# A change to a kernel

A Trainium2 kernel in raw Bass. Each change is traced through the code before it is run; then its result is given, and at the end why.

## The inputs

From the reference program:

~~~python
kernel_name = 'mk_gnn_preln_d4_gnn_r64_d0ae34'
~~~

The reference program's inputs, by name, type and shape:

~~~text
x: float32 [50000, 64]
src: int32 [25000]
dst: int32 [25000]
edge_attr_32: float32 [25000, 32]
edge_type_32: int32 [25000]
L0_gnn_w_m1: float32 [160, 128]
L0_gnn_b_m1: float32 [128]
L0_gnn_w_m2: float32 [128, 128]
L0_gnn_b_m2: float32 [128]
L0_gnn_w_u1: float32 [192, 128]
L0_gnn_b_u1: float32 [128]
L0_gnn_w_u2: float32 [128, 64]
L0_gnn_b_u2: float32 [64]
L1_gnn_basis: float32 [30, 64, 64]
L1_gnn_coeff: float32 [32, 30]
L1_gnn_self_weight: float32 [64, 64]
L1_gnn_bias: float32 [64]
L3_gnn_W: float32 [64, 64]
L3_gnn_b: float32 [64]
L3_gnn_gamma: float32 [64]
L3_gnn_beta: float32 [64]
~~~

## The kernel

This version passes the check below. Parts that the changes do not touch are left out, as marked.

~~~python
from contextlib import ExitStack
import concourse.bass as bass
from concourse import mybir
from concourse.alu_op_type import AluOpType as ALU
ACT = mybir.ActivationFunctionType
F32 = mybir.dt.float32
BF16 = mybir.dt.bfloat16
I32 = mybir.dt.int32
AX = mybir.AxisListType
P = 128
NODES = 50000
EDGES = 25000
D = 64
# ... lines 14 to 17 left out
TG = 4
GS = TG * P
EG = -(-EDGES // GS)
SLOTS = EG * GS
ET = SLOTS // P
PAD = SLOTS - EDGES
ROWS = ET // 2
FAR = 65536
NP = 125
NPP = NODES // NP
NG = 8
DG = NPP // NG
HALF = NG // 2 * NP
SUM_ROWS = -(-(NODES + GS) // P) * P
CLEAR = SUM_ROWS // P * (D + 1) // 25
TINY = 1e-30
LN_EPS = 1e-5
COUNT_CHUNK = SLOTS // 7
class Group:
# ... lines 37 to 46 left out
    def half(self):
# ... lines 48 to 51 left out
    def within(self, count):
        return not isinstance(self.pair, int) or 0 <= self.off < count
    def from_first(self):
        return not isinstance(self.pair, int) or self.off >= 1
    def from_second(self):
        return not isinstance(self.pair, int) or self.off >= 2
def rounds(eng, groups, skew, step):
    first = (skew + 3) // 2 * 2
    last = groups // 2 * 2
    for r in range(first):
        step(Group(0, r))
    with eng.Fori(first // 2, last // 2) as pair:
        step(Group(pair, 0))
        step(Group(pair, 1))
    for r in range(last, groups + skew):
        step(Group(0, r))
def center_rows(vec, done, n, rows, total, centered):
    vec.tensor_reduce(total, rows, AX.X, ALU.add).then_inc(done, 1)
    vec.wait_ge(done, n + 1)
    vec.scalar_tensor_tensor(out=centered, in0=rows, scalar=float(D),
                             in1=total.unsqueeze(2).to_broadcast(list(centered.shape)),
                             op0=ALU.mult, op1=ALU.subtract).then_inc(done, 1)
def scale_rows(vec, done, centered, inverse, out, relu=True):
    scale = inverse.unsqueeze(2).to_broadcast(list(out.shape))
    if relu:
        vec.scalar_tensor_tensor(out=out, in0=centered, scalar=0.0, in1=scale,
                                 op0=ALU.max, op1=ALU.mult).then_inc(done, 1)
# ... lines 79 to 82 left out
def build(nc, x, src, dst, attr, etype, w_m1, b_m1, w_m2, b_m2, w_u1, b_u1, w_u2, b_u2,
# ... lines 84 to 102 left out
    k.x2_table = nc.dram_tensor("x2_table", [NODES, D], F32)
    k.sum_table = nc.dram_tensor("sum_table", [SUM_ROWS, D + 1], F32)
    with ExitStack() as ctx:
        def sb(name, shape, dt=F32, stack=ctx):
            return stack.enter_context(nc.sbuf_tensor(name, shape, dt))
        def sem(name, stack=ctx):
            return stack.enter_context(nc.semaphore(name))
        def pair_of_sems(name, stack=ctx):
            return [sem(name + "0", stack), sem(name + "1", stack)]
        k.sb, k.sem, k.pair_of_sems = sb, sem, pair_of_sems
        k.bank = [ctx.enter_context(nc.psum_tensor(f"bank{i}", [P, 512], F32)) for i in range(8)]
        k.slots = sb("slots", [P, 2 * ET * D])
        k.x_dst = k.slots[:, 0:ET * D].rearrange("p (t d) -> p t d", d=D)
        k.x_src = k.slots[:, ET * D:2 * ET * D].rearrange("p (t d) -> p t d", d=D)
        k.same = sb("same", [P, SLOTS], BF16)
# ... lines 118 to 124 stand in the diff
        k.ones_row = sb("ones_row", [1, P])
        k.eps_col = sb("eps_col", [P, 1])
# ... lines 127 to 141 left out
        k.gamma_b = sb("gamma_b", [P, D])
        k.beta_b = sb("beta_b", [P, D])
# ... lines 144 to 150 left out
def prepare(nc, k):
    with ExitStack() as ctx:
        def sb(name, shape, dt=F32):
            return k.sb(name, shape, dt, ctx)
        def sem(name):
            return k.sem(name, ctx)
# ... lines 157 to 196 left out
        copied = sem("copied")
# ... lines 198 to 224 left out
        with nc.Block() as block:
            @block.sync
            def _(sp):
# ... lines 228 to 300 left out
            def _(pool):
# ... lines 302 to 322 left out
            def _(pe):
                pe.wait_ge(coeff_in, 32)
                for c in range(8):
                    if c >= 4:
                        pe.wait_ge(rel_copied, c - 3)
                    pe.matmul(k.bank[c % 4][0:RELS, :], coeff[:, :], basis_t[:, c * 512:(c + 1) * 512],
                              start=True, stop=True).then_inc(rel_mm, 1)
                pe.wait_ge(order_v, 5)
                pe.matmul(k.bank[4][0:1, 0:1], falls_sum[:, :], ones_col[0:ROWS, :],
                          start=True, stop=True).then_inc(falls_added, 1)
                pe.wait_ge(consts, 5)
                pe.wait_ge(arrays_v, 10)
                for n, a in enumerate((src_in, gath, scat)):
                    for c in range(2):
                        pe.transpose(k.bank[5 + n][:, c * ROWS:(c + 1) * ROWS], a[:, c, :],
                                     k.ident[0:ROWS, 0:ROWS]).then_inc(turned, 1)
                for c in range(2):
                    pe.transpose(k.bank[5][:, (2 + c) * ROWS:(3 + c) * ROWS], srcf[:, c, :],
                                 k.ident[0:ROWS, 0:ROWS]).then_inc(turned, 1)
            @block.scalar
            def _(act):
                for c in range(8):
                    act.wait_ge(rel_mm, c + 1)
                    act.activation(rel[:, c * 512:(c + 1) * 512], k.bank[c % 4][0:RELS, :], ACT.Copy).then_inc(rel_copied, 1)
            @block.vector
            def _(vec):
# ... lines 349 to 374 left out
                with vec.If(unsorted > 0):
# ... lines 376 to 379 left out
                    with vec.Fori(0, ET) as t:
# ... lines 381 to 401 left out
                        vec.tensor_reduce(rank[:, :], counts[:, :], AX.X, ALU.add).then_inc(rank_v, 1)
# ... lines 403 to 413 left out
                vec.tensor_scalar(gath[:, :, :], cur[:, :, :], float(NODES - 1), None, ALU.min).then_inc(arrays_v, 1)
                vec.tensor_scalar(src_in[:, :, :], srcf[:, :, :], float(NODES - 1), None, ALU.min).then_inc(arrays_v, 1)
                vec.wait_ge(arrays_v, 9)
                vec.scalar_tensor_tensor(out=scat[:, :, :], in0=nxt[:, :, :], scalar=float(FAR), in1=cur[:, :, :],
                                         op0=ALU.mult, op1=ALU.add).then_inc(arrays_v, 1)
                vec.wait_ge(turned, 8)
                for n, a in enumerate((k.src_idx, k.dst_idx, k.last_idx)):
                    vec.tensor_copy(a[:, :], k.bank[5 + n][:, 0:ET]).then_inc(idx_ready, 1)
                vec.tensor_copy(k.src_key[:, :], k.bank[5][:, ET:2 * ET]).then_inc(idx_ready, 1)
                vec.wait_ge(idx_ready, 6)
def stage_index(pool, copied, g, ring, idx):
# ... lines 425 to 433 stand in the diff
    pool.sem_inc(settled, 1)
    for to, table, idx, ring in reads:
        stage_index(pool, copied, g, ring, idx)
    pool.wait_ge(copied, (g.n + 1) * len(reads))
    pool.sem_inc(settled, 1)
# ... lines 439 to 445 stand in the diff
    stage_index(pool, copied, g, ring, idx)
    pool.wait_ge(copied, g.n + 1)
# ... lines 448 to 454 stand in the diff
            return k.sb(name, [shape[0], 2] + shape[1:], dt, ctx)
        def sem(name):
            return k.sem(name, ctx)
        rows = two("rows", [NP, NG, D])
        cen0 = two("cen0", [NP, NG, D])
        res0 = two("res0", [NP, NG, D])
# ... lines 461 to 467 stand in the diff
        inverse = k.sb("inverse", [NP, 2, NG], F32, ctx)
        h0t = k.sb("h0t", [P, HALF], F32, ctx)
        h1t = k.sb("h1t", [P, HALF], F32, ctx)
        ut = k.sb("ut", [H, 2, HALF], F32, ctx)
        src_ring = k.sb("src_ring", [P, 2, TG], I32, ctx)
        dst_ring = k.sb("dst_ring", [P, 2, TG], I32, ctx)
        xs_ring = k.sb("xs_ring", [P, 2, TG, D], F32, ctx)
        xd_ring = k.sb("xd_ring", [P, 2, TG, D], F32, ctx)
        x_in = k.pair_of_sems("x_in", ctx)
        ln0, ln1, added2 = sem("ln0"), sem("ln1"), sem("added2")
# ... lines 478 to 483 left out
        pe_wait = sem("pe_wait")
        x1_out = k.pair_of_sems("x1_out", ctx)
        x2_out = k.pair_of_sems("x2_out", ctx)
        gathered = k.pair_of_sems("gathered", ctx)
        kept = k.pair_of_sems("kept", ctx)
        idx_copied = sem("idx_copied")
        pool_wait = sem("pool_wait")
        def nodes(a, g):
            return a.rearrange("(p j) d -> p j d", p=NP)[:, bass.ds(g.n * NG, NG), :]
        with nc.Block() as block:
            @block.sync
            def _(sp):
                def step(r):
                    g = r
                    if g.within(DG):
                        if g.from_second():
                            sp.wait_ge(ln0, (g - 2).n * 5 + 5)
                        sp.dma_start(rows[:, g.buf], nodes(k.x, g)).then_inc(x_in[g.buf], 16)
                    g = r - 2
                    if g.within(EG):
                        sp.wait_ge(gathered[g.buf], (g.half + 1) * (2 * TG * 16))
                        sp.dma_start(k.x_src[:, bass.ds(g.n * TG, TG), :], xs_ring[:, g.buf]).then_inc(kept[g.buf], 16)
                        sp.dma_start(k.x_dst[:, bass.ds(g.n * TG, TG), :], xd_ring[:, g.buf]).then_inc(kept[g.buf], 16)
                    g = r - 3
                    if g.within(DG):
                        sp.wait_ge(ln1, g.n * 5 + 1)
# ... lines 510 to 522 stand in the diff
                stage_index(pool, idx_copied, Group(0, 0), src_ring, k.src_idx)
                stage_index(pool, idx_copied, Group(0, 0), dst_ring, k.dst_idx)
                def gather(r, j):
                    for ring, index in ((xs_ring, src_ring), (xd_ring, dst_ring)):
                        gather_rows(pool, ring[:, r.buf, j, :], k.x, index[:, r.buf, j:j + 1]).then_inc(gathered[r.buf], 16)
                def step(r):
                    if r.from_second():
                        pool.wait_ge(kept[r.buf], r.half * 32)
                    pool.wait_ge(idx_copied, r.n * 2 + 2)
                    pool.sem_inc(pool_wait, 1)
                    gather(r, 0)
                    gather(r, 1)
                    if (r + 1).within(EG):
                        if r.from_first():
                            pool.wait_ge(gathered[(r + 1).buf], (r + 1).half * (2 * TG * 16))
                            pool.sem_inc(pool_wait, 1)
                        stage_index(pool, idx_copied, r + 1, src_ring, k.src_idx)
                        stage_index(pool, idx_copied, r + 1, dst_ring, k.dst_idx)
                    gather(r, 2)
                    gather(r, 3)
                rounds(pool, EG, 0, step)
            @block.vector
            def _(vec):
                def step(r):
                    g = r
                    if g.within(DG):
                        vec.wait_ge(x_in[g.buf], (g.half + 1) * 16)
                        if g.from_second():
                            vec.wait_ge(t0_done, (g - 2).n + 1)
                        center_rows(vec, ln0, g.n * 5, rows[:, g.buf], sums[:, 0, :], cen0[:, g.buf])
                    g = r - 4
# ... lines 554 to 565 stand in the diff
                        if g.from_second():
                            vec.wait_ge(x1_out[g.buf], g.half * 16)
                        vec.tensor_tensor(res1[:, g.buf], res0[:, g.buf],
                                          k.bank[6][0:NP, :].rearrange("p (j d) -> p j d", d=D), ALU.add).then_inc(ln1, 1)
                        vec.wait_ge(ln1, g.n * 5 + 1)
                        if g.from_second():
                            vec.wait_ge(t1_done, (g - 2).n + 1)
                        center_rows(vec, ln1, g.n * 5 + 1, res1[:, g.buf], sums[:, 1, :], cen1[:, g.buf])
                    live = [m for m in range(2) if (r - 2 * m).within(DG)]
                    if not live:
                        return
                    for m, ln, done in ((0, ln0, sq0_done), (1, ln1, sq1_done)):
                        if m in live:
                            vec.wait_ge(done, (r - 2 * m).n + 1)
                            vec.tensor_reduce(roots[:, m, :], squares[:, m], AX.X, ALU.add).then_inc(ln, 1)
                    vec.wait_ge(rooted, r.n + 1)
                    vec.reciprocal(inverse[:, live[0]:live[-1] + 1, :], roots[:, live[0]:live[-1] + 1, :]).then_inc(inverted, 1)
# ... lines 583 to 587 left out
                    if g.within(DG):
                        scale_rows(vec, ln0, cen0[:, g.buf], inverse[:, 0, :], cen0[:, g.buf])
                        vec.wait_ge(ln0, g.n * 5 + 4)
                        vec.tensor_tensor(res0[:, g.buf], rows[:, g.buf], cen0[:, g.buf], ALU.add).then_inc(ln0, 1)
                rounds(vec, DG, 4, step)
            @block.scalar
            def _(act):
# ... lines 595 to 633 left out
            def _(pe):
# ... lines 635 to 643 left out
                def step(r):
                    g = r - 1
                    if g.within(DG):
# ... lines 647 to 649 left out
                        pe.sem_inc(pe_wait, 1)
                        turn(g, cen0, 0, t0_done)
                    g = r - 3
                    if g.within(DG):
# ... lines 654 to 656 left out
                        pe.sem_inc(pe_wait, 1)
                        turn(g, cen1, 2, t1_done)
                    g = r - 1
                    if g.within(DG):
                        pe.wait_ge(h0t_done, g.n + 1)
                        for c in range(2):
                            if g.from_first():
                                pe.wait_ge(ut_done, g.n * 2 + c - 1)
                            pe.matmul(k.bank[4 + c][:, 0:HALF], k.wu1x[c * D:(c + 1) * D, :], h0t[c * D:(c + 1) * D, :],
                                      start=True, stop=True).then_inc(u1_done, 1)
                    g = r - 3
# ... lines 668 to 674 stand in the diff
                                           start=False, stop=True, skip_group_check=True)
                        mm.then_inc(self_done, 1)
                    g = r - 1
                    if g.within(DG):
                        pe.wait_ge(ut_done, g.n * 2 + 2)
                        if g.from_first():
                            pe.wait_ge(ln1, g.n * 5 - 4)
                        bias_first(6, k.bu2_row[:, :])
                        for j in range(NG):
                            at = j // 2 * NP
# ... lines 685 to 688 left out
def layer0(nc, k):
    with ExitStack() as ctx:
        def sb(name, shape, dt=F32):
            return k.sb(name, shape, dt, ctx)
        def sem(name):
            return k.sem(name, ctx)
# ... lines 695 to 699 left out
        stats = sb("l0_stats", [P, 3 * TG])
# ... lines 701 to 711 left out
        last_ring = sb("l0_last_ring", [P, 2, TG], I32)
        zeros = sb("l0_zeros", [P, CLEAR])
        attr_in = k.pair_of_sems("l0_attr_in", ctx)
        ln0, ln1 = sem("l0_ln0"), sem("l0_ln1")
# ... lines 716 to 723 left out
        pe_wait, pool_wait, idx_copied = sem("l0_pe_wait"), sem("l0_pool_wait"), sem("l0_idx_copied")
        scattered = k.pair_of_sems("l0_scattered", ctx)
        zeroed, cleared = sem("l0_zeroed"), sem("l0_cleared")
        sum_flat = k.sum_table[:, :].rearrange("n d -> (n d)").rearrange("(c p f) -> c p f", p=P, f=CLEAR)
        def x_dst(g):
            return k.x_dst[:, bass.ds(g.n * TG, TG), :]
        def x_src(g):
            return k.x_src[:, bass.ds(g.n * TG, TG), :]
        def spans(r):
            return (0 if r.within(EG) else 2 * TG), (3 * TG if (r - 3).within(EG) else 2 * TG)
        with nc.Block() as block:
            @block.sync
            def _(sp):
                def step(r):
                    if r.from_second():
                        sp.wait_ge(turned, (r - 2).n + 1)
                    sp.dma_start(attr[:, r.buf], k.attr_s[bass.ds(r.n * GS, GS), :].rearrange("(t p) c -> p t c", p=P)
                                 ).then_inc(attr_in[r.buf], 16)
                sp.wait_ge(zeroed, 1)
                for c in range(sum_flat.shape[0]):
                    sp.dma_start(sum_flat[c], zeros[:, :]).then_inc(cleared, 16)
                rounds(sp, EG, 0, step)
                sp.wait_ge(cleared, sum_flat.shape[0] * 16)
            @block.gpsimd
            def _(pool):
                def step(g):
                    scatter_group(pool, g, x1, ln1, g.n * 5 + 1, k.x1_table, k.last_idx, last_ring,
                                  idx_copied, scattered, pool_wait)
                rounds(pool, EG, 0, step)
                for b in range(2):
                    pool.wait_ge(scattered[b], (EG + 1 - b) // 2 * TG * 16)
            @block.vector
            def _(vec):
# ... lines 757 to 821 left out
            def _(act):
# ... lines 823 to 873 left out
            def _(pe):
# ... lines 875 to 940 left out
def layer1(nc, k):
    with ExitStack() as ctx:
        def sb(name, shape, dt=F32):
            return k.sb(name, shape, dt, ctx)
        def sem(name):
            return k.sem(name, ctx)
# ... lines 947 to 954 left out
        stats = sb("l1_stats", [P, TG])
# ... lines 956 to 963 left out
        x2 = sb("l1_x2", [P, 2, TG, D])
        src_ring = sb("l1_src_ring", [P, 2, TG], I32)
        last_ring = sb("l1_last_ring", [P, 2, TG], I32)
        wrel_in, types_in = sem("l1_wrel_in"), k.pair_of_sems("l1_types_in", ctx)
        gathered, scattered = k.pair_of_sems("l1_gathered", ctx), k.pair_of_sems("l1_scattered", ctx)
# ... lines 969 to 972 left out
        pe_wait, pool_wait = sem("l1_pe_wait"), sem("l1_pool_wait")
        src_copied, last_copied = sem("l1_src_copied"), sem("l1_last_copied")
        with nc.Block() as block:
            @block.sync
            def _(sp):
                sp.dma_start(wrel[:, :, :], k.rel_rows[:, :].rearrange("(k r) (i o) -> (r i) k o", r=2, o=D)).then_inc(wrel_in, 16)
                def step(r):
                    if r.from_second():
                        sp.wait_ge(z_made, (r - 1).n * PAIRS)
                    sp.dma_start(types[:, r.buf, :], k.type_row[bass.ds(r.n * GS, GS)].partition_broadcast(P)
                                 ).then_inc(types_in[r.buf], 16)
                rounds(sp, EG, 0, step)
            @block.gpsimd
            def _(pool):
                def step(r):
                    g = r
                    if g.within(EG):
                        if g.from_second():
                            pool.wait_ge(ln, (g - 2).n * 5 + 2)
                        gather_group(pool, g, ((xs[:, g.buf], k.x1_table, k.src_idx, src_ring),),
                                     src_copied, gathered, pool_wait)
                    g = r - 4
                    if g.within(EG):
                        scatter_group(pool, g, x2, updated, g.n * 5 + 5, k.x2_table, k.last_idx, last_ring,
                                      last_copied, scattered, pool_wait)
                rounds(pool, EG, 4, step)
                for b in range(2):
                    pool.wait_ge(scattered[b], (EG + 1 - b) // 2 * TG * 16)
            @block.vector
            def _(vec):
# ... lines 1003 to 1065 left out
            def _(act):
# ... lines 1067 to 1087 left out
            def _(pe):
# ... lines 1089 to 1124 left out
def layer2(nc, k):
    with ExitStack() as ctx:
        def sb(name, shape, dt=F32):
            return k.sb(name, shape, dt, ctx)
        def sem(name):
            return k.sem(name, ctx)
        SIDES = 2 * TG
        xx = sb("l2_xx", [P, 2, TG, 2, D])
# ... lines 1133 to 1135 left out
        stats = sb("l2_stats", [P, SIDES])
# ... lines 1137 to 1149 left out
        before = sb("l2_before", [P, TG])
        away = sb("l2_away", [P, TG])
        drop_i = sb("l2_drop_i", [P, TG], I32)
        drop = sb("l2_drop", [P, TG])
        sums = sb("l2_sums", [P, 2, TG, D + 1])
        src_ring = sb("l2_src_ring", [P, 2, TG], I32)
        dst_ring = sb("l2_dst_ring", [P, 2, TG], I32)
        add_ring = sb("l2_add_ring", [P, 2, TG], I32)
        gathered, kept, key_in = (k.pair_of_sems("l2_" + n, ctx) for n in ("gathered", "kept", "key_in"))
        ln, dots, packed = sem("l2_ln"), sem("l2_dots"), sem("l2_packed")
        sq_done, h_sq_done = sem("l2_sq_done"), sem("l2_h_sq_done")
        rooted, normed, inverted, exped = sem("l2_rooted"), sem("l2_normed"), sem("l2_inverted"), sem("l2_exped")
# ... lines 1162 to 1168 stand in the diff
            @block.sync
            def _(sp):
                def step(r):
                    g = r
                    if g.within(EG):
                        if g.from_second():
                            sp.wait_ge(packed, (g - 1).n * PACK)
                        sp.dma_start(key_row[:, g.buf, :], k.src_row[bass.ds(g.n * GS, GS)].partition_broadcast(P)
                                     ).then_inc(key_in[g.buf], 16)
                    g = r - 1
# ... lines 1179 to 1188 stand in the diff
                pool.iota(drop_i[:, :], pattern=[[P, TG]], base=NODES, channel_multiplier=1).then_inc(consts, 1)
                pool.wait_ge(consts, 2)
                pool.affine_select(out=earlier[:, :, :], in_=earlier[:, :, :], compare_op=ALU.is_gt, fill=0.0,
                                   base=0, pattern=[[P, TG], [-1, GS]], channel_multiplier=1).then_inc(consts, 1)
                def step(r):
                    g = r
# ... lines 1195 to 1201 stand in the diff
                    g = r - 3
                    if g.within(EG):
                        pool.wait_ge(sums_out, g.n + 1)
                        pool.wait_ge(indexed, g.n + 1)
                        if g.from_first():
                            pool.wait_ge(added, g.n * (TG * 16))
                        pool.sem_inc(pool_wait, 1)
                        for t in range(TG):
                            pool.indirect_dma_start(
                                k.sum_table[:, :], bass.IndirectOffsetOnAxis(ap=add_ring[:, g.buf, t:t + 1], axis=0),
                                sums[:, g.buf, t, :], None, compute_op=ALU.add).then_inc(added, 16)
# ... lines 1213 to 1215 left out
            def _(vec):
                vec.wait_ge(consts, 3)
                vec.tensor_copy(drop[:, :], drop_i[:, :]).then_inc(consts, 1)
                def step(r):
                    g = r - 2
                    if g.within(EG):
# ... lines 1222 to 1224 left out
                        vec.tensor_tensor(v[:, :, 0:D], h[:, g.buf, :, 1, :], e[:, g.buf, :].unsqueeze(2).to_broadcast([P, TG, D]),
                                          ALU.mult).then_inc(packed, 1)
                        vec.tensor_copy(v[:, :, D], e[:, g.buf, :]).then_inc(packed, 1)
                        vec.wait_ge(key_in[g.buf], (g.half + 1) * 16)
                        key = k.src_key[:, bass.ds(g.n * TG, TG)]
                        vec.tensor_copy(away[:, :], key).then_inc(packed, 1)
                        vec.wait_ge(packed, g.n * PACK + 3)
                        for t in range(TG):
                            vec.tensor_scalar(equal[:, t, :], key_row[:, g.buf, :], away[:, t:t + 1], None,
                                              ALU.is_equal).then_inc(packed, 1)
                        for t in range(TG):
                            vec.wait_ge(packed, g.n * PACK + 4 + t)
                            vec.scalar_tensor_tensor(out=junk[:, t, :], in0=equal[:, t, :], scalar=1.0, in1=earlier[:, t, :],
                                                     op0=ALU.mult, op1=ALU.mult, accum_out=before[:, t:t + 1]).then_inc(packed, 1)
# ... lines 1239 to 1250 stand in the diff
                    g = r
                    if g.within(EG):
                        vec.wait_ge(gathered[g.buf], (g.half + 1) * (2 * TG * 16))
                        center_rows(vec, ln, g.n * 4, sides(xx, g), stats[:, :], sides(h, g))
                    g = r - 1
                    if g.within(EG):
                        vec.tensor_tensor(prod[:, :, :], h[:, g.buf, :, 0, :], h[:, g.buf, :, 1, :], ALU.mult).then_inc(dots, 1)
                        vec.wait_ge(dots, g.n * 7 + 1)
                        vec.tensor_reduce(dot[:, :], prod[:, :, :], AX.X, ALU.add).then_inc(dots, 1)
                    g = r
                    if g.within(EG):
                        vec.wait_ge(sq_done, g.n + 1)
                        vec.tensor_reduce(roots[:, :], squares[:, :, :], AX.X, ALU.add).then_inc(ln, 1)
                    g = r - 1
                    if g.within(EG):
                        vec.wait_ge(h_sq_done, g.n + 1)
                        vec.tensor_reduce(norms[:, :, :].rearrange("p t s -> p (t s)"), h_squares[:, :, :], AX.X, ALU.add).then_inc(dots, 1)
# ... lines 1268 to 1287 left out
            def _(act):
                def step(r):
# ... lines 1290 to 1312 left out
                    if g.within(EG):
                        act.wait_ge(dots, g.n * 7 + 7)
                        if g.from_second():
                            act.wait_ge(packed, (g - 1).n * PACK)
# ... lines 1317 to 1319 left out
            def _(pe):
                def step(g):
                    pe.wait_ge(packed, g.n * PACK + 3 + TG)
                    if g.from_first():
                        pe.wait_ge(sums_out, g.n)
                    pe.sem_inc(pe_wait, 1)
                    for t in range(TG):
                        for u in range(TG):
                            mm = pe.matmul(k.bank[0][:, t * (D + 1):(t + 1) * (D + 1)], equal[:, u, t * P:(t + 1) * P],
                                           v[:, u, :], start=u == 0, stop=u == TG - 1)
                    mm.then_inc(summed, 1)
                rounds(pe, EG, 0, step)
def layer3(nc, k):
    with ExitStack() as ctx:
        def sb(name, shape, dt=F32):
# ... lines 1335 to 1345 stand in the diff
        roots = sb("l3_roots", [P, 2, TG])
        inverse = sb("l3_inverse", [P, 2, TG])
        ht = sb("l3_ht", [D, GS])
        msg = sb("l3_msg", [D, 2, GS])
        agg = sb("l3_agg", [D, 2, GS])
        deg = sb("l3_deg", [P, TG])
# ... lines 1352 to 1417 stand in the diff
                        if g.from_second():
                            vec.wait_ge(rows_done, (g - 2).n + 1)
                        if g.from_first():
                            vec.wait_ge(scanned, g.n)
                        vec.tensor_tensor_scan(agg[:, g.buf, :], k.same[0:D, bass.ds(g.n * GS, GS)], msg[:, g.buf, :],
                                               agg[:, (g - 1).buf, GS - 1:GS] if g.from_first() else 0.0,
# ... lines 1424 to 1430 stand in the diff
                        vec.reciprocal(deg[:, :], deg[:, :]).then_inc(lnb, 1)
                        vec.wait_ge(lnb, n + 2)
                        vec.wait_ge(rows_done, g.n + 1)
                        vec.scalar_tensor_tensor(out=mean[:, :, :], in0=sums, scalar=0.0,
                                                 in1=deg[:, :].unsqueeze(2).to_broadcast([P, TG, D]),
                                                 op0=ALU.max, op1=ALU.mult).then_inc(lnb, 1)
                        vec.wait_ge(lnb, n + 3)
                        center_rows(vec, lnb, n + 3, mean[:, :, :], stats[:, 1, :], y[:, :, :])
# ... lines 1439 to 1441 left out
                    for m, g, ln, done in ((0, r, lna, sqa_done), (1, r - 3, lnb, sqb_done)):
                        if g.within(EG):
                            vec.wait_ge(done, g.n + 1)
                            vec.tensor_reduce(roots[:, m, :], squares[:, m], AX.X, ALU.add).then_inc(ln, 1)
                    vec.wait_ge(rooted, r.n + 1)
                    vec.reciprocal(inverse[:, lo:hi, :], roots[:, lo:hi, :]).then_inc(inverted, 1)
                    vec.wait_ge(inverted, r.n + 1)
                    g = r
                    if g.within(EG):
# ... lines 1451 to 1484 stand in the diff
                        act.wait_ge(turned, g.n + 1)
                        if g.from_first():
# ... lines 1487 to 1489 left out
                        if g.from_second():
                            act.wait_ge(scanned, (g - 2).n + 1)
                        act.activation(msg[:, g.buf, :], k.bank[1][0:D, :], ACT.Identity, bias=k.b3c[:, 0:1]).then_inc(msg_done, 1)
                rounds(act, EG, 3, step)
            @block.tensor
            def _(pe):
# ... lines 1496 to 1502 stand in the diff
                        for t in range(TG):
                            mm = pe.transpose(k.bank[0][0:D, t * P:(t + 1) * P], h[:, g.buf, t, :], k.ident[:, :])
                        mm.then_inc(turned, 1)
                    g = r - 2
# ... lines 1507 to 1513 stand in the diff
                        mm.then_inc(rows_done, 1)
                    g = r
                    if g.within(EG):
                        pe.wait_ge(ht_done, g.n + 1)
                        if g.from_first():
                            pe.wait_ge(msg_done, g.n)
                        pe.sem_inc(pe_wait, 1)
                        pe.matmul(k.bank[1][0:D, :], k.w3[:, :], ht[:, :], start=True, stop=True).then_inc(m_done, 1)
                rounds(pe, EG, 2, step)
def write_last(nc, k):
    with ExitStack() as ctx:
        rows = k.sb("out_rows", [P, 2, TG, D], F32, ctx)
        last_ring = k.sb("out_last_ring", [P, 2, TG], I32, ctx)
        copied, idx_copied, pool_wait, act_wait = (
            k.sem("out_" + n, ctx) for n in ("copied", "idx_copied", "pool_wait", "act_wait"))
        scattered = k.pair_of_sems("out_scattered", ctx)
        with nc.Block() as block:
            @block.scalar
            def _(act):
                def step(g):
                    if g.from_second():
                        act.wait_ge(scattered[g.buf], g.half * (TG * 16))
                        act.sem_inc(act_wait, 1)
                    act.activation(rows[:, g.buf], k.x_dst[:, bass.ds(g.n * TG, TG), :], ACT.Copy).then_inc(copied, 1)
                rounds(act, EG, 0, step)
# ... lines 1539 to 1545 stand in the diff
_INS = ["x", "src", "dst", "edge_attr_32", "edge_type_32", "L0_gnn_w_m1", "L0_gnn_b_m1", "L0_gnn_w_m2",
        "L0_gnn_b_m2", "L0_gnn_w_u1", "L0_gnn_b_u1", "L0_gnn_w_u2", "L0_gnn_b_u2", "L1_gnn_basis",
# ... lines 1548 to 1566 left out
~~~

## The check

Each version is built for the chip and then run in the instruction-level simulator with its race detector on. The run must end, and the outputs must be finite and agree with the reference within bounds. A version can fail by a data race, a semaphore race, a deadlock, NaN or inf, wrong values, a read of memory that it has not written, or a refusal by the build. The simulator fills memory that was never written with NaN and refuses most reads of bytes that still belong to an earlier tile.

## Change 1, to the kernel above

~~~diff
--- before.py
+++ after.py
@@ -118,7 +118,6 @@
         k.src_idx = sb("src_idx", [P, ET], I32)
         k.dst_idx = sb("dst_idx", [P, ET], I32)
         k.last_idx = sb("last_idx", [P, ET], I32)
-        k.first_idx = sb("first_idx", [P, ET], I32)
         k.src_key = sb("src_key", [P, ET])
         k.degree = sb("degree", [P, ET])
         k.ident = sb("ident", [P, P])
@@ -425,9 +424,9 @@
     pool.tensor_copy(ring[:, g.buf, :], idx[:, bass.ds(g.n * TG, TG)]).then_inc(copied, 1)
 def gather_rows(pool, to, table, index):
     return pool.indirect_dma_start(to, None, table[:, :], bass.IndirectOffsetOnAxis(ap=index, axis=0))
-def scatter_rows(pool, table, frm, index):
+def scatter_rows(pool, table, frm, index, **how):
     return pool.indirect_dma_start(table[:, :], bass.IndirectOffsetOnAxis(ap=index, axis=0), frm, None,
-                                   bounds_check=NODES - 1, oob_is_err=False)
+                                   bounds_check=NODES - 1, oob_is_err=False, **how)
 def gather_group(pool, g, reads, copied, gathered, settled):
     if g.from_second():
         pool.wait_ge(gathered[g.buf], g.half * (len(reads) * TG * 16))
@@ -439,7 +438,7 @@
     for t in range(TG):
         for to, table, idx, ring in reads:
             gather_rows(pool, to[:, t], table, ring[:, g.buf, t:t + 1]).then_inc(gathered[g.buf], 16)
-def scatter_group(pool, g, rows, ready, count, table, idx, ring, copied, scattered, settled):
+def scatter_group(pool, g, rows, ready, count, table, idx, ring, copied, scattered, settled, **how):
     if g.from_second():
         pool.wait_ge(scattered[g.buf], g.half * (TG * 16))
     pool.sem_inc(settled, 1)
@@ -448,7 +447,7 @@
     pool.wait_ge(ready, count)
     pool.sem_inc(settled, 1)
     for t in range(TG):
-        scatter_rows(pool, table, rows[:, g.buf, t, :], ring[:, g.buf, t:t + 1]).then_inc(scattered[g.buf], 16)
+        scatter_rows(pool, table, rows[:, g.buf, t, :], ring[:, g.buf, t:t + 1], **how).then_inc(scattered[g.buf], 16)
 def dense(nc, k):
     with ExitStack() as ctx:
         def two(name, shape, dt=F32):
@@ -461,7 +460,6 @@
         cen1 = two("cen1", [NP, NG, D])
         res1 = two("res1", [NP, NG, D])
         res2 = two("res2", [NP, NG, D])
-        outs = two("outs", [NP, NG, D])
         squares = k.sb("squares", [NP, 2, NG, D], F32, ctx)
         sums = k.sb("sums", [NP, 2, NG], F32, ctx)
         roots = k.sb("roots", [NP, 2, NG], F32, ctx)
@@ -510,13 +508,12 @@
                         sp.dma_start(nodes(k.x1_table, g), res1[:, g.buf]).then_inc(x1_out[g.buf], 16)
                     g = r - 5
                     if g.within(DG):
-                        sp.wait_ge(added2, g.n * 2 + 2)
+                        sp.wait_ge(added2, g.n + 1)
                         sp.dma_start(nodes(k.x2_table, g), res2[:, g.buf]).then_inc(x2_out[g.buf], 16)
-                        sp.dma_start(nodes(k.out, g), outs[:, g.buf]).then_inc(x2_out[g.buf], 16)
                 rounds(sp, DG, 5, step)
                 for b in range(2):
                     sp.wait_ge(x1_out[b], (DG + 1 - b) // 2 * 16)
-                    sp.wait_ge(x2_out[b], (DG + 1 - b) // 2 * 32)
+                    sp.wait_ge(x2_out[b], (DG + 1 - b) // 2 * 16)
                     sp.wait_ge(kept[b], (EG + 1 - b) // 2 * 32)
             @block.gpsimd
             def _(pool):
@@ -554,12 +551,9 @@
                     if g.within(DG):
                         vec.wait_ge(self_done, g.n + 1)
                         if g.from_second():
-                            vec.wait_ge(x2_out[g.buf], g.half * 32)
+                            vec.wait_ge(x2_out[g.buf], g.half * 16)
                         vec.tensor_tensor(res2[:, g.buf], res1[:, g.buf],
                                           k.bank[7][0:NP, :].rearrange("p (j d) -> p j d", d=D), ALU.add).then_inc(added2, 1)
-                        vec.wait_ge(added2, g.n * 2 + 1)
-                        vec.tensor_tensor(outs[:, g.buf], res2[:, g.buf],
-                                          k.beta_b[0:NP, :].unsqueeze(1).to_broadcast([NP, NG, D]), ALU.add).then_inc(added2, 1)
                     g = r - 2
                     if g.within(DG):
                         vec.wait_ge(u2_done, g.n + 1)
@@ -668,7 +662,7 @@
                     if g.within(DG):
                         pe.wait_ge(h1t_done, g.n + 1)
                         if g.from_first():
-                            pe.wait_ge(added2, g.n * 2 - 1)
+                            pe.wait_ge(added2, g.n)
                         bias_first(7, k.brel_row[:, :])
                         for j in range(NG // 2):
                             mm = pe.matmul(k.bank[7][0:NP, j * P:(j + 1) * P], h1t[:, j * NP:(j + 1) * NP], k.wself[:, :],
@@ -1162,7 +1156,7 @@
         summed, sums_out, added = sem("l2_summed"), sem("l2_sums_out"), sem("l2_added")
         consts, indexed = sem("l2_consts"), sem("l2_indexed")
         pe_wait, pool_wait, idx_copied = sem("l2_pe_wait"), sem("l2_pool_wait"), sem("l2_idx_copied")
-        PACK = 7 + 2 * TG
+        PACK = 6 + 2 * TG
         def sides(a, g):
             return a[:, g.buf].rearrange("p t s d -> p (t s) d")
         with nc.Block() as block:
@@ -1179,10 +1173,9 @@
                     if g.within(EG):
                         sp.wait_ge(gathered[g.buf], (g.half + 1) * (2 * TG * 16))
                         sp.dma_start(k.x_src[:, bass.ds(g.n * TG, TG), :], xx[:, g.buf, :, 0, :]).then_inc(kept[g.buf], 16)
-                        sp.dma_start(k.x_dst[:, bass.ds(g.n * TG, TG), :], xx[:, g.buf, :, 1, :]).then_inc(kept[g.buf], 16)
                 rounds(sp, EG, 1, step)
                 for b in range(2):
-                    sp.wait_ge(kept[b], (EG + 1 - b) // 2 * 32)
+                    sp.wait_ge(kept[b], (EG + 1 - b) // 2 * 16)
             @block.gpsimd
             def _(pool):
                 pool.memset(earlier[:, :, :], 1.0).then_inc(consts, 1)
@@ -1195,7 +1188,7 @@
                     if g.within(EG):
                         if g.from_second():
                             pool.wait_ge(ln, (g - 2).n * 4 + 2)
-                            pool.wait_ge(kept[g.buf], g.half * 32)
+                            pool.wait_ge(kept[g.buf], g.half * 16)
                         gather_group(pool, g, ((xx[:, g.buf, :, 0, :], k.x2_table, k.src_idx, src_ring),
                                                (xx[:, g.buf, :, 1, :], k.x2_table, k.dst_idx, dst_ring)),
                                      idx_copied, gathered, pool_wait)
@@ -1239,12 +1232,10 @@
                         vec.wait_ge(packed, g.n * PACK + 3 + 2 * TG)
                         vec.tensor_scalar(before[:, :], before[:, :], 0.5, None, ALU.is_gt).then_inc(packed, 1)
                         vec.wait_ge(packed, g.n * PACK + 4 + 2 * TG)
-                        vec.scalar_tensor_tensor(out=k.first_idx[:, bass.ds(g.n * TG, TG)], in0=before[:, :], scalar=float(FAR),
-                                                 in1=away[:, :], op0=ALU.mult, op1=ALU.add).then_inc(packed, 1)
                         vec.tensor_tensor(away[:, :], drop[:, :], away[:, :], ALU.subtract).then_inc(packed, 1)
+                        vec.wait_ge(packed, g.n * PACK + 5 + 2 * TG)
+                        vec.tensor_tensor(away[:, :], away[:, :], before[:, :], ALU.mult).then_inc(packed, 1)
                         vec.wait_ge(packed, g.n * PACK + 6 + 2 * TG)
-                        vec.tensor_tensor(away[:, :], away[:, :], before[:, :], ALU.mult).then_inc(packed, 1)
-                        vec.wait_ge(packed, g.n * PACK + 7 + 2 * TG)
                         if g.from_second():
                             vec.wait_ge(added, (g - 1).n * (TG * 16))
                         vec.tensor_tensor(add_ring[:, g.buf, :], away[:, :], key, ALU.add).then_inc(indexed, 1)
@@ -1335,11 +1326,14 @@
             return k.sb(name, shape, dt, ctx)
         def sem(name):
             return k.sem(name, ctx)
-        ss = sb("l3_ss", [P, 2, TG, 2, D + 1])
-        total = sb("l3_total", [P, TG, 2])
-        change = sb("l3_change", [P, TG, 2, D])
+        ss = sb("l3_ss", [P, 2, TG, D + 1])
+        total = sb("l3_total", [P, TG])
+        change = sb("l3_change", [P, TG, D])
         x3 = sb("l3_x3", [P, TG, D])
-        outs = sb("l3_outs", [P, 2, TG, D])
+        x2 = sb("l3_x2", [NP, 2, NG, D])
+        node_sums = sb("l3_node_sums", [NP, 2, NG, D + 1])
+        node_total = sb("l3_node_total", [NP, NG])
+        outs = sb("l3_outs", [NP, 2, NG, D])
         h = sb("l3_h", [P, 2, TG, D])
         squares = sb("l3_squares", [P, 2, TG, D])
         stats = sb("l3_stats", [P, 2, TG])
@@ -1352,66 +1346,84 @@
         mean = sb("l3_mean", [P, TG, D])
         y = sb("l3_y", [P, TG, D])
         src_ring = sb("l3_src_ring", [P, 2, TG], I32)
-        dst_ring = sb("l3_dst_ring", [P, 2, TG], I32)
-        first_ring = sb("l3_first_ring", [P, 2, TG], I32)
-        gathered, scattered = k.pair_of_sems("l3_gathered", ctx), k.pair_of_sems("l3_scattered", ctx)
+        gathered = k.pair_of_sems("l3_gathered", ctx)
+        nodes_in, out_stored, outed = k.pair_of_sems("l3_nodes_in", ctx), k.pair_of_sems("l3_out_stored", ctx), sem("l3_outed")
         lna, lnb = sem("l3_lna"), sem("l3_lnb")
         sqa_done, sqb_done, rooted, inverted = sem("l3_sqa_done"), sem("l3_sqb_done"), sem("l3_rooted"), sem("l3_inverted")
         turned, ht_done, m_done, msg_done = sem("l3_turned"), sem("l3_ht_done"), sem("l3_m"), sem("l3_msg_done")
         scanned, rows_done = sem("l3_scanned"), sem("l3_rows")
-        pe_wait, pool_wait, idx_copied, first_copied = (sem("l3_" + n) for n in ("pe_wait", "pool_wait", "idx_copied", "first_copied"))
+        pe_wait, pool_wait, idx_copied = (sem("l3_" + n) for n in ("pe_wait", "pool_wait", "idx_copied"))
         def x_dst(g):
             return k.x_dst[:, bass.ds(g.n * TG, TG), :]
         def x_src(g):
             return k.x_src[:, bass.ds(g.n * TG, TG), :]
         def live(r):
             return (0 if r.within(EG) else 1), (2 if (r - 3).within(EG) else 1)
+        def nodes(a, g):
+            return a[0:NODES, :].rearrange("(p j) d -> p j d", p=NP)[:, bass.ds(g.n * NG, NG), :]
         with nc.Block() as block:
+            @block.sync
+            def _(sp):
+                def step(r):
+                    g = r
+                    if g.within(DG):
+                        if g.from_second():
+                            sp.wait_ge(outed, (g - 2).n * 5 + 5)
+                        sp.dma_start(x2[:, g.buf], nodes(k.x2_table, g)).then_inc(nodes_in[g.buf], 16)
+                        sp.dma_start(node_sums[:, g.buf], nodes(k.sum_table, g)).then_inc(nodes_in[g.buf], 16)
+                    g = r - 1
+                    if g.within(DG):
+                        sp.wait_ge(outed, g.n * 5 + 5)
+                        sp.dma_start(nodes(k.out, g), outs[:, g.buf]).then_inc(out_stored[g.buf], 16)
+                rounds(sp, DG, 1, step)
+                for b in range(2):
+                    sp.wait_ge(out_stored[b], (DG + 1 - b) // 2 * 16)
             @block.gpsimd
             def _(pool):
                 def step(r):
                     g = r
                     if g.within(EG):
                         if g.from_second():
-                            pool.wait_ge(lna, (g - 2).n * 10 + 3)
-                        gather_group(pool, g, ((ss[:, g.buf, :, 0, :], k.sum_table, k.src_idx, src_ring),
-                                               (ss[:, g.buf, :, 1, :], k.sum_table, k.dst_idx, dst_ring)),
+                            pool.wait_ge(lna, (g - 2).n * 8 + 3)
+                        gather_group(pool, g, ((ss[:, g.buf], k.sum_table, k.src_idx, src_ring),),
                                      idx_copied, gathered, pool_wait)
-                    g = r - 1
-                    if g.within(EG):
-                        if g.from_first():
-                            pool.wait_ge(scattered[(g - 1).buf], ((g - 1).half + 1) * (TG * 16))
-                        scatter_group(pool, g, outs, lna, g.n * 10 + 6, k.out, k.first_idx, first_ring,
-                                      first_copied, scattered, pool_wait)
-                rounds(pool, EG, 1, step)
-                for b in range(2):
-                    pool.wait_ge(scattered[b], (EG + 1 - b) // 2 * TG * 16)
+                rounds(pool, EG, 0, step)
             @block.vector
             def _(vec):
                 def step(r):
                     g = r
                     if g.within(EG):
-                        n = g.n * 10
-                        vec.wait_ge(gathered[g.buf], (g.half + 1) * (2 * TG * 16))
-                        vec.tensor_scalar(total[:, :, :], ss[:, g.buf, :, :, D], TINY, None, ALU.max).then_inc(lna, 1)
+                        n = g.n * 8
+                        vec.wait_ge(gathered[g.buf], (g.half + 1) * (TG * 16))
+                        vec.tensor_scalar(total[:, :], ss[:, g.buf, :, D], TINY, None, ALU.max).then_inc(lna, 1)
                         vec.wait_ge(lna, n + 1)
-                        vec.reciprocal(total[:, :, :], total[:, :, :]).then_inc(lna, 1)
+                        vec.reciprocal(total[:, :], total[:, :]).then_inc(lna, 1)
                         vec.wait_ge(lna, n + 2)
-                        vec.tensor_tensor(change[:, :, :, :].rearrange("p t s d -> p (t s) d"),
-                                          ss[:, g.buf, :, :, 0:D].rearrange("p t s d -> p (t s) d"),
-                                          total[:, :, :].rearrange("p t s -> p (t s)").unsqueeze(2).to_broadcast([P, 2 * TG, D]),
-                                          ALU.mult).then_inc(lna, 1)
+                        vec.tensor_tensor(change[:, :, :], ss[:, g.buf, :, 0:D],
+                                          total[:, :].unsqueeze(2).to_broadcast([P, TG, D]), ALU.mult).then_inc(lna, 1)
                         vec.wait_ge(lna, n + 3)
-                        vec.tensor_tensor(x3[:, :, :], change[:, :, 0, :], x_src(g), ALU.add).then_inc(lna, 1)
-                        vec.tensor_tensor(x_dst(g), change[:, :, 1, :], x_dst(g), ALU.add).then_inc(lna, 1)
+                        vec.tensor_tensor(x3[:, :, :], change[:, :, :], x_src(g), ALU.add).then_inc(lna, 1)
                         vec.wait_ge(lna, n + 4)
                         if g.from_second():
-                            vec.wait_ge(scattered[g.buf], g.half * (TG * 16))
-                        vec.tensor_tensor(outs[:, g.buf], x3[:, :, :], k.beta_b[:, :].unsqueeze(1).to_broadcast([P, TG, D]),
-                                          ALU.add).then_inc(lna, 1)
-                        if g.from_second():
                             vec.wait_ge(turned, (g - 2).n + 1)
-                        center_rows(vec, lna, n + 6, x3[:, :, :], stats[:, 0, :], h[:, g.buf])
+                        center_rows(vec, lna, n + 4, x3[:, :, :], stats[:, 0, :], h[:, g.buf])
+                    g = r
+                    if g.within(DG):
+                        n = g.n * 5
+                        vec.wait_ge(nodes_in[g.buf], (g.half + 1) * 32)
+                        vec.tensor_scalar(node_total[:, :], node_sums[:, g.buf, :, D], TINY, None, ALU.max).then_inc(outed, 1)
+                        vec.wait_ge(outed, n + 1)
+                        vec.reciprocal(node_total[:, :], node_total[:, :]).then_inc(outed, 1)
+                        vec.wait_ge(outed, n + 2)
+                        if g.from_second():
+                            vec.wait_ge(out_stored[g.buf], g.half * 16)
+                        vec.tensor_tensor(outs[:, g.buf], node_sums[:, g.buf, :, 0:D],
+                                          node_total[:, :].unsqueeze(2).to_broadcast([NP, NG, D]), ALU.mult).then_inc(outed, 1)
+                        vec.wait_ge(outed, n + 3)
+                        vec.tensor_tensor(outs[:, g.buf], outs[:, g.buf], x2[:, g.buf], ALU.add).then_inc(outed, 1)
+                        vec.wait_ge(outed, n + 4)
+                        vec.tensor_tensor(outs[:, g.buf], outs[:, g.buf],
+                                          k.beta_b[0:NP, :].unsqueeze(1).to_broadcast([NP, NG, D]), ALU.add).then_inc(outed, 1)
                     g = r - 2
                     if g.within(EG):
                         vec.wait_ge(msg_done, g.n + 1)
@@ -1424,7 +1436,7 @@
                                                ALU.mult, ALU.add).then_inc(scanned, 1)
                     g = r - 3
                     if g.within(EG):
-                        n = g.n * 10
+                        n = g.n * 8
                         sums = k.bank[2][:, 0:TG * D].rearrange("p (t d) -> p t d", d=D)
                         vec.tensor_scalar(deg[:, :], k.degree[:, bass.ds(g.n * TG, TG)], 1e-6, None, ALU.add).then_inc(lnb, 1)
                         vec.wait_ge(lnb, n + 1)
@@ -1451,34 +1463,29 @@
                         scale_rows(vec, lna, h[:, g.buf], inverse[:, 0, :], h[:, g.buf])
                     g = r - 3
                     if g.within(EG):
-                        n = g.n * 10
+                        n = g.n * 8
                         scale_rows(vec, lnb, y[:, :, :], inverse[:, 1, :], y[:, :, :], relu=False)
                         vec.wait_ge(lnb, n + 7)
-                        vec.tensor_tensor(y[:, :, :], y[:, :, :], k.gamma_b[:, :].unsqueeze(1).to_broadcast([P, TG, D]),
+                        vec.tensor_tensor(x_dst(g), y[:, :, :], k.gamma_b[:, :].unsqueeze(1).to_broadcast([P, TG, D]),
                                           ALU.mult).then_inc(lnb, 1)
-                        vec.wait_ge(lnb, n + 8)
-                        vec.tensor_tensor(y[:, :, :], y[:, :, :], k.beta_b[:, :].unsqueeze(1).to_broadcast([P, TG, D]),
-                                          ALU.add).then_inc(lnb, 1)
-                        vec.wait_ge(lnb, n + 9)
-                        vec.tensor_tensor(x_dst(g), x_dst(g), y[:, :, :], ALU.add).then_inc(lnb, 1)
                 rounds(vec, EG, 3, step)
             @block.scalar
             def _(act):
                 def step(r):
                     g = r
                     if g.within(EG):
-                        act.wait_ge(lna, g.n * 10 + 8)
+                        act.wait_ge(lna, g.n * 8 + 6)
                         act.activation(squares[:, 0], h[:, g.buf], ACT.Square, scale=0.125).then_inc(sqa_done, 1)
                     g = r - 3
                     if g.within(EG):
-                        act.wait_ge(lnb, g.n * 10 + 5)
+                        act.wait_ge(lnb, g.n * 8 + 5)
                         act.activation(squares[:, 1], y[:, :, :], ACT.Square, scale=0.125).then_inc(sqb_done, 1)
                     lo, hi = live(r)
                     if lo < hi:
                         if r.within(EG):
-                            act.wait_ge(lna, r.n * 10 + 9)
+                            act.wait_ge(lna, r.n * 8 + 7)
                         if (r - 3).within(EG):
-                            act.wait_ge(lnb, (r - 3).n * 10 + 6)
+                            act.wait_ge(lnb, (r - 3).n * 8 + 6)
                         act.activation(roots[:, lo:hi, :], roots[:, lo:hi, :], ACT.Sqrt, bias=k.eps_col[:, 0:1]).then_inc(rooted, 1)
                     g = r
                     if g.within(EG):
@@ -1496,7 +1503,7 @@
                 def step(r):
                     g = r
                     if g.within(EG):
-                        pe.wait_ge(lna, g.n * 10 + 10)
+                        pe.wait_ge(lna, g.n * 8 + 8)
                         if g.from_first():
                             pe.wait_ge(ht_done, g.n)
                         pe.sem_inc(pe_wait, 1)
@@ -1507,7 +1514,7 @@
                     if g.within(EG):
                         pe.wait_ge(scanned, g.n + 1)
                         if g.from_first():
-                            pe.wait_ge(lnb, g.n * 10 - 7)
+                            pe.wait_ge(lnb, g.n * 8 - 5)
                         pe.sem_inc(pe_wait, 1)
                         for t in range(TG):
                             mm = pe.transpose(k.bank[2][:, t * D:(t + 1) * D], agg[:, g.buf, t * P:(t + 1) * P], k.ident[0:D, 0:D])
@@ -1539,7 +1546,8 @@
             @block.gpsimd
             def _(pool):
                 def step(g):
-                    scatter_group(pool, g, rows, copied, g.n + 1, k.out, k.last_idx, last_ring, idx_copied, scattered, pool_wait)
+                    scatter_group(pool, g, rows, copied, g.n + 1, k.out, k.last_idx, last_ring, idx_copied, scattered, pool_wait,
+                                  compute_op=ALU.add)
                 rounds(pool, EG, 0, step)
                 for b in range(2):
                     pool.wait_ge(scattered[b], (EG + 1 - b) // 2 * TG * 16)
~~~

### Trace

1. Hunks in order.
   - `first_idx` ([P, 196] I32) is dropped.
   - `scatter_rows` and `scatter_group` forward `**how`.
   - dense: `outs` goes, `added2` drops from 2 to 1 per group, and `x2_out` from 32 to 16.
   - layer2: PACK goes from 7+2*TG to 6+2*TG, the `first_idx` op goes, the x_dst store goes, and `kept` drops from 32 to 16.
   - layer3: `ss` keeps only the source side. A new sync stream loads `x2` and `node_sums` and stores `outs` to `k.out`. `lna` and `lnb` go from 10 to 8 per group. `x_dst` now takes y*gamma only.
   - write_last: scatters with `compute_op=ALU.add`.

2. Constants: EG = 49, ET = 196, SLOTS = 25088, NPP = 400, DG = 50, TG = 4, SUM_ROWS = 395*128 = 50560.

3. dense, `added2`. The one remaining increment is on `res2 = res1 + bank[7]`. The store waits `g.n + 1`, so group 0 waits 1. Bank 7 is rewritten for group g after `pe.wait_ge(added2, g.n)`, that is, after group g-1 was read. `x2_out[buf]` rises 16 per store: group 2 waits 16, group 48 waits 24*16, and the end waits 25*16 on each parity. Counts agree.

4. dense, removed wait. `vec.wait_ge(added2, g.n * 2 + 1)` also stood between the read of `res1[:, g.buf]` for r-4 and the write of the same parity for r-2. Is that write-after-read now open? Both are VectorE instructions on one strict FIFO, and the Trainium skill's Vector page says a next op does not start until the pipe empties, while it warns only that read-after-write is unsafe. The warned direction is not present. The earlier version also had the same shape: the `first_idx` op read `away`, and the next instruction overwrote `away`, with no wait between. Closed. Nothing in the next instruction reads `res2` on VectorE.

5. layer2, `packed`. v product 1, copy 2, `away` 3, equals 4..7, junk sums 8..11, threshold 12, subtract 13, product 14. PACK = 6+8 = 14. The waits are 4+2*TG = 12 before the subtract, 13 before the product and 14 before `add_ring`. Each names the instruction just before it. The tensor engine's `3 + TG` = 7 still names the last equal; sync's `(g - 1).n * PACK` for g = 2 is 14, all of group 0.

6. layer2, `kept`. One store per group, so group 2 waits 16 and the last waits are 25*16 and 24*16. The destination half of `xx` loses its store and with it a reader; its remaining printed reader is `center_rows`, finished at `ln` (g-2)*4+2, which the pool still waits for. Does anyone need x2 in `k.x_dst` afterwards? layer3 formerly read it; now its first touch there is the write of y*gamma. write_last reads it after that. Closed.

7. layer3, `lna`. total 1, reciprocal 2, change 3, x3 4, center 5 and 6, roots 7, scale 8. Waits: act 6 and 7, pe 8, pool (g-2)*8+3 (the last read of `ss`). `center_rows(..., n + 4, ...)` waits n+5 inside. All match. `lnb`: deg 1, reciprocal 2, mean 3, center 4 and 5, roots 6, scale 7, gamma 8. Act waits 5 and 6; pe waits 8g-5 = 8(g-1)+3, the read of bank 2. All match.

8. layer3 gather. One read with TG = 4 gives 64 per group. Vector waits `(g.half + 1) * (TG * 16)`; `gather_group` with `len(reads)` = 1 gives the same number and `copied` g+1. `rounds(pool, EG, 0)` runs 0, 1, then 2..47, then 48. `to[:, t]` is [P, 65], matching a sum_table row.

9. layer3 node stream in VectorE. `rounds(vec, EG, 3)` runs 0..5 static, 6..47 in the loop, 48..51 static. `g.within(DG)` is true for 0..49, so all 50 node groups are done, two of them (48, 49) in the tail. Sync runs 0..3, 4..49, 50, and stores group 49 at trip 50.

10. `outed` is 5 per group. Trip 0 loads group 0; trip 1 loads group 1, waits 5, stores 0; trip 2 waits 5, loads 2, waits 10, stores 1. Vector's group 2 waits `nodes_in[0]` 64 and `out_stored[0]` 16. Could this cycle? Group 2's load needs only `outed` 5, and store 0 needs only the same. Vector's other waits do not depend on sync. No cycle. Last: store 49 waits 250, then 25*16 on each parity.

11. Shared counters with several DMAs in flight: `nodes_in[buf]` carries two loads, and the wait takes the full 32 of the group. The next loads on that parity are issued after `outed` of g-2, after vector passed its wait. Store g is issued after vector has passed the wait for store g-2. No early fill.

12. Hazards inside the node stream. `node_total` is waited at n+1 and n+2; `outs` at n+3 and n+4 before each in-place add; the fifth increment gates the store. The next group's write of `node_total` follows its earlier reader on the FIFO and after the n+3 wait.

13. Who wrote the DRAM bytes? x2_table is covered by dense and updated by layer1's scatter, whose `scattered` waits end its block. sum_table rows 0..49999 are zeroed in layer0 and accumulated in layer2; the closing wait on `added` would lie in left-out lines, but gathers already consumed that table in layer3. Rows and columns fit: 125*400 = 50000.

14. Values. A node that is no source has zero sums: max(0, 1e-30), reciprocal 1e30, times 0 is 0, finite. `out` becomes x2 + change + beta; the last-edge scatter adds y*gamma. Formerly a destination got x2 + change + y*gamma + beta, a mere source x2 + change + beta, and others res2 + beta. The same sums in all cases.

15. The accumulate. GpSimd issues it, and the skill's DMA page allows accumulate only there; it also warns that a repeated row, or overlapping accumulates, lose additions. Is any row repeated? `scat = nxt * FAR + cur` sends every slot but the last of a run beyond `NODES - 1`, so kept rows look unique given sorted order, across groups in flight too. The plain writes of `k.out` ended with `sp.wait_ge(out_stored[b], ...)` in the previous block. One doubt remains: `bounds_check` together with `compute_op` appears nowhere before; layer2's accumulate used spare rows. The Trainium skill does not say that they exclude each other.

16. Space. layer3 grows by 4096 + 4160 + 2048 + 32 less 2080 + 1024 + 16 + 64, about 7 KiB, while `first_idx` returns 784 bytes everywhere. layer2, with `earlier`, `equal` and `junk` of TG*GS entries each, looks larger than layer3. Partition slices `beta_b[0:NP]` start at 0. Operands are SBUF fp32.

17. Weighing: every count and buffer reuse closes on a printed line. The riskiest access is the accumulating scatter into `k.out`; it is closed by the `out_stored` waits and unique `last_idx` rows, with slight doubt over bounds checking under accumulation. The forecast is a pass.

Verdict before the run: it passes the check (chance of passing: 86 in 100).

### Result

The version failed with a data race.

~~~text
RaceCondition: Single-core race (core 0)
WRITE(res1) without proper synchronization with prior op READ(res1) which is DVE instruction #67, but this WRITE is only synchronized with DVE instructions through #65.
Prior Instruction I-890 : DVE TensorTensor wait:S[self_done]>=1 out=[dt.float32@res2_set:[[1024, 125], [1, 512]]] in=[dt.float32@res1_set:[[1024, 125], [1, 512]], dt.float32@bank7_set:[[512, 125], [1, 512]]] op=AluOpType.add  update:S[added2]++1
Current Instruction I-893 : DVE TensorTensor wait:S[x1_out0]>=16 out=[dt.float32@res1_set:[[1024, 125], [1, 512]]] in=[dt.float32@res0_set:[[1024, 125], [1, 512]], dt.float32@bank6_set:[[512, 125], [1, 512]]] op=AluOpType.add  update:S[ln1]++1
~~~

## Trying a fix

The message names two VectorE instructions: I-890, DVE #67, reads `res1` and updates `added2`; I-893 then writes the same 125 by 512 elements, while its ordering on VectorE reaches only #65. In trip 4 of `dense`, `r - 4` is group 0 and `r - 2` is group 2, both on buffer 0. The wait `x1_out0>=16` covers the sync store of group 0, not this read. Change 1 deleted `vec.wait_ge(added2, g.n * 2 + 1)`, which had ordered the pair. Step 4 saw this and wrongly trusted queue order. A repair can make VectorE wait for the read's own increment, now number `g.n + 1`, and needs no return of `outs`. The other printed reuses in layers 2 and 3 still have a VectorE wait between read and overwrite.

~~~diff
--- before.py
+++ after.py
@@ -555,4 +555,5 @@
                         vec.tensor_tensor(res2[:, g.buf], res1[:, g.buf],
                                           k.bank[7][0:NP, :].rearrange("p (j d) -> p j d", d=D), ALU.add).then_inc(added2, 1)
+                        vec.wait_ge(added2, g.n + 1)
                     g = r - 2
                     if g.within(DG):
~~~

The wait takes the increment of the add that reads `res1`, so the write for `r - 2` follows that read in every trip. The increment comes from the instruction just issued and needs no other engine, so no cycle arises; counts and space stay unchanged. The first fault stopped the run early, so the node stream of layer3 and the accumulating scatter with `bounds_check` remain untested. Their counts close on paper; a pass is likely. Chance of passing: 83 in 100.

The patched version passed the check.

The run confirms the missing wait as the fault, and change 1 otherwise passes as a whole, though the patched version was not run on a chip. The patch cures the fault and keeps every part of the change. In trips 52 and 53 the added wait protects nothing, since `r - 2` is past the last group; just before the `res1` write would do.

## Why change 1 failed

The rule that decides the case comes from the message: issue order on one engine did not order this write after the earlier read. Before the change, the wait that let the `outs` add read `res2` also held VectorE until the earlier add had completed. Harm on a chip is not run and not settled; the Trainium skill's PSUM page calls the VectorE queue strict FIFO.

The trace in hindsight. Step 4 named the exact pair and closed it wrongly: "Both are VectorE instructions on one strict FIFO". It took the lack of a warning for write-after-read as an ordering. It also cited the pipe emptying and left out what the Vector page adds in the same paragraph, that an op which is not held starts earlier.

Its precedent was weak. In the passing code the subtract that overwrote `away` after the `first_idx` op also read `away` itself and covered four elements per partition. The `res1` write does not read `res1`. Why the checker accepted that pair is not shown, so it could not license this one.

Before the run, listing everything the deleted wait ordered would have left the r-2 write with `u2_done` and `x1_out` only, neither raised by the r-4 add. The patched version supplies the wait on that add's own increment. Step 17's "every count and buffer reuse closes on a printed line" fails because of step 4.

To carry over. When a wait goes together with the instruction it served, list every later access on the same engine that it also held back and that conflicts with an earlier one, and look for a remaining wait that covers the earlier access. For this race detector, VectorE program order did not close such a write-after-read.
